# Filler matmuls on the tensor engine in the first two pipeline steps of the attention phase

A Trainium2 kernel in raw Bass, reviewed for correctness before it was run.

## The reference

~~~python
import numpy as np
import jax
import jax.numpy as jnp
def _softmax(x, axis=-1):
    return jax.nn.softmax(x, axis=axis)
def _gelu(x):
    return jax.nn.gelu(x, approximate=True)
def _silu(x):
    return jax.nn.silu(x)
def _sigmoid(x):
    return jax.nn.sigmoid(x)
def _layernorm(x, axis=-1, eps=1e-05):
    m = jnp.mean(x, axis=axis, keepdims=True)
    v = jnp.var(x, axis=axis, keepdims=True)
    return (x - m) / jnp.sqrt(v + eps)
def _scatter_add(tgt, idx, src, axis=0):
    return tgt.at[idx].add(src)
def _segment_sum(src, seg, n):
    return jax.ops.segment_sum(src, seg, n)
kernel_name = 'mk_seq_postln_d1_jaxref_r8_28d36d'
def setup_inputs(seed: int=0):
    np.random.seed(seed)
    _w = jnp.asarray
    def _L0_attn_setup():
        import jax, jax.numpy as jnp
        import numpy as np
        N, L, D, A, F, B = (4, 512, 128, 128, 512, 8)
        EPS_LN = 1e-06
        EPS_Z = 1e-06
        def _layernorm(x, scale, bias):
            m = jnp.mean(x, axis=-1, keepdims=True)
            v = jnp.mean(jnp.square(x - m), axis=-1, keepdims=True)
            return (x - m) * jax.lax.rsqrt(v + EPS_LN) * scale + bias
        def _block(x, p):
            Wq, bq, Wk, bk, Wv, bv, Wo, bo, ln1_s, ln1_b, Wf1, bf1, Wf2, bf2, ln2_s, ln2_b = p
            residual = x
            q = jnp.einsum('nld,da->nla', x, Wq) + bq
            k = jnp.einsum('nld,da->nla', x, Wk) + bk
            v = jnp.einsum('nld,da->nla', x, Wv) + bv
            Q = jax.nn.elu(q) + 1.0
            K = jax.nn.elu(k) + 1.0
            KV = jnp.einsum('nsh,nsh->nh', K, v)
            Ksum = jnp.sum(K, axis=1)
            Z = 1.0 / (Q * Ksum[:, None, :] + EPS_Z)
            V = Q * KV[:, None, :] * Z
            attn = jax.nn.gelu(jnp.einsum('nla,ad->nld', V, Wo) + bo)
            x = _layernorm(attn + residual, ln1_s, ln1_b)
            residual = x
            h = jax.nn.gelu(jnp.einsum('nld,df->nlf', x, Wf1) + bf1)
            ff = jax.nn.gelu(jnp.einsum('nlf,fd->nld', h, Wf2) + bf2)
            x = _layernorm(ff + residual, ln2_s, ln2_b)
            return (x, None)
        key = jax.random.key(seed)
        ks = jax.random.split(key, 10)
        s = 0.02
        x = jax.random.normal(ks[0], (N, L, D), dtype=jnp.float32)
        Wq = jax.random.normal(ks[1], (B, D, A), dtype=jnp.float32) * s
        Wk = jax.random.normal(ks[2], (B, D, A), dtype=jnp.float32) * s
        Wv = jax.random.normal(ks[3], (B, D, A), dtype=jnp.float32) * s
        Wo = jax.random.normal(ks[4], (B, A, D), dtype=jnp.float32) * s
        Wf1 = jax.random.normal(ks[5], (B, D, F), dtype=jnp.float32) * s
        Wf2 = jax.random.normal(ks[6], (B, F, D), dtype=jnp.float32) * s
        return {'x': x, 'Wq': Wq, 'bq': jnp.zeros((B, A), jnp.float32), 'Wk': Wk, 'bk': jnp.zeros((B, A), jnp.float32), 'Wv': Wv, 'bv': jnp.zeros((B, A), jnp.float32), 'Wo': Wo, 'bo': jnp.zeros((B, D), jnp.float32), 'ln1_s': jnp.ones((B, D), jnp.float32), 'ln1_b': jnp.zeros((B, D), jnp.float32), 'Wf1': Wf1, 'bf1': jnp.zeros((B, F), jnp.float32), 'Wf2': Wf2, 'bf2': jnp.zeros((B, D), jnp.float32), 'ln2_s': jnp.ones((B, D), jnp.float32), 'ln2_b': jnp.zeros((B, D), jnp.float32)}
    _L0_attn_in = _L0_attn_setup()
    def _L0_ffn_setup():
        import jax, jax.numpy as jnp
        import numpy as np
        EPS_LN = 1e-05
        EPS_GATE = 1e-08
        def layer_norm(x, gamma, beta):
            mu = jnp.mean(x, axis=-1, keepdims=True)
            var = jnp.mean(jnp.square(x - mu), axis=-1, keepdims=True)
            return (x - mu) * jax.lax.rsqrt(var + EPS_LN) * gamma + beta
        key = jax.random.key(seed)
        ks = jax.random.split(key, 8)
        B, S, D, E, H = (4, 512, 128, 4, 256)
        s_in = 1.0 / np.sqrt(D)
        s_h = 1.0 / np.sqrt(H)
        return {'h': jax.random.normal(ks[0], (B, S, D), dtype=jnp.float32), 'router_w': jax.random.uniform(ks[1], (E, D), jnp.float32, -s_in, s_in), 'rn_g': jnp.ones((D,), jnp.float32), 'rn_b': jnp.zeros((D,), jnp.float32), 'w1': jax.random.uniform(ks[2], (E, D, H), jnp.float32, -s_in, s_in), 'ln_g': jnp.ones((E, H), jnp.float32), 'ln_b': jnp.zeros((E, H), jnp.float32), 'w2': jax.random.uniform(ks[3], (E, H, D), jnp.float32, -s_h, s_h), 'on_g': jnp.ones((D,), jnp.float32), 'on_b': jnp.zeros((D,), jnp.float32)}
    _L0_ffn_in = _L0_ffn_setup()
    _d = {'L0_attn_x': _L0_attn_in['x'], 'L0_attn_Wq': _L0_attn_in['Wq'], 'L0_attn_bq': _L0_attn_in['bq'], 'L0_attn_Wk': _L0_attn_in['Wk'], 'L0_attn_bk': _L0_attn_in['bk'], 'L0_attn_Wv': _L0_attn_in['Wv'], 'L0_attn_bv': _L0_attn_in['bv'], 'L0_attn_Wo': _L0_attn_in['Wo'], 'L0_attn_bo': _L0_attn_in['bo'], 'L0_attn_ln1_s': _L0_attn_in['ln1_s'], 'L0_attn_ln1_b': _L0_attn_in['ln1_b'], 'L0_attn_Wf1': _L0_attn_in['Wf1'], 'L0_attn_bf1': _L0_attn_in['bf1'], 'L0_attn_Wf2': _L0_attn_in['Wf2'], 'L0_attn_bf2': _L0_attn_in['bf2'], 'L0_attn_ln2_s': _L0_attn_in['ln2_s'], 'L0_attn_ln2_b': _L0_attn_in['ln2_b'], 'L0_ffn_router_w': _L0_ffn_in['router_w'], 'L0_ffn_rn_g': _L0_ffn_in['rn_g'], 'L0_ffn_rn_b': _L0_ffn_in['rn_b'], 'L0_ffn_w1': _L0_ffn_in['w1'], 'L0_ffn_ln_g': _L0_ffn_in['ln_g'], 'L0_ffn_ln_b': _L0_ffn_in['ln_b'], 'L0_ffn_w2': _L0_ffn_in['w2'], 'L0_ffn_on_g': _L0_ffn_in['on_g'], 'L0_ffn_on_b': _L0_ffn_in['on_b']}
    _x0 = _d['L0_attn_x']
    _d['L0_attn_x'] = jax.random.normal(jax.random.fold_in(jax.random.key(seed), 1), (2, 2048, 128), dtype=_x0.dtype)
    del _x0
    return _d
def reference(L0_attn_x, L0_attn_Wq, L0_attn_bq, L0_attn_Wk, L0_attn_bk, L0_attn_Wv, L0_attn_bv, L0_attn_Wo, L0_attn_bo, L0_attn_ln1_s, L0_attn_ln1_b, L0_attn_Wf1, L0_attn_bf1, L0_attn_Wf2, L0_attn_bf2, L0_attn_ln2_s, L0_attn_ln2_b, L0_ffn_router_w, L0_ffn_rn_g, L0_ffn_rn_b, L0_ffn_w1, L0_ffn_ln_g, L0_ffn_ln_b, L0_ffn_w2, L0_ffn_on_g, L0_ffn_on_b):
    def _L0_attn_ref(x, Wq, bq, Wk, bk, Wv, bv, Wo, bo, ln1_s, ln1_b, Wf1, bf1, Wf2, bf2, ln2_s, ln2_b):
        import jax, jax.numpy as jnp
        import numpy as np
        N, L, D, A, F, B = (4, 512, 128, 128, 512, 8)
        EPS_LN = 1e-06
        EPS_Z = 1e-06
        def _layernorm(x, scale, bias):
            m = jnp.mean(x, axis=-1, keepdims=True)
            v = jnp.mean(jnp.square(x - m), axis=-1, keepdims=True)
            return (x - m) * jax.lax.rsqrt(v + EPS_LN) * scale + bias
        def _block(x, p):
            Wq, bq, Wk, bk, Wv, bv, Wo, bo, ln1_s, ln1_b, Wf1, bf1, Wf2, bf2, ln2_s, ln2_b = p
            residual = x
            q = jnp.einsum('nld,da->nla', x, Wq) + bq
            k = jnp.einsum('nld,da->nla', x, Wk) + bk
            v = jnp.einsum('nld,da->nla', x, Wv) + bv
            Q = jax.nn.elu(q) + 1.0
            K = jax.nn.elu(k) + 1.0
            KV = jnp.einsum('nsh,nsh->nh', K, v)
            Ksum = jnp.sum(K, axis=1)
            Z = 1.0 / (Q * Ksum[:, None, :] + EPS_Z)
            V = Q * KV[:, None, :] * Z
            attn = jax.nn.gelu(jnp.einsum('nla,ad->nld', V, Wo) + bo)
            x = _layernorm(attn + residual, ln1_s, ln1_b)
            residual = x
            h = jax.nn.gelu(jnp.einsum('nld,df->nlf', x, Wf1) + bf1)
            ff = jax.nn.gelu(jnp.einsum('nlf,fd->nld', h, Wf2) + bf2)
            x = _layernorm(ff + residual, ln2_s, ln2_b)
            return (x, None)
        params = (Wq, bq, Wk, bk, Wv, bv, Wo, bo, ln1_s, ln1_b, Wf1, bf1, Wf2, bf2, ln2_s, ln2_b)
        out, _ = jax.lax.scan(_block, x, params)
        return out
    def _L0_ffn_ref(h, router_w, rn_g, rn_b, w1, ln_g, ln_b, w2, on_g, on_b):
        import jax, jax.numpy as jnp
        import numpy as np
        EPS_LN = 1e-05
        EPS_GATE = 1e-08
        def layer_norm(x, gamma, beta):
            mu = jnp.mean(x, axis=-1, keepdims=True)
            var = jnp.mean(jnp.square(x - mu), axis=-1, keepdims=True)
            return (x - mu) * jax.lax.rsqrt(var + EPS_LN) * gamma + beta
        D = h.shape[-1]
        h_norm = layer_norm(h, rn_g, rn_b)
        g = jax.nn.softmax(jnp.einsum('bsd,ed->bse', h_norm, router_w), axis=-1)
        top2_w, top2_idx = jax.lax.top_k(g, 2)
        top2_w = top2_w / (jnp.sum(top2_w, axis=-1, keepdims=True) + EPS_GATE)
        hid = jnp.einsum('bsd,edh->bseh', h, w1)
        hid = jax.nn.relu(layer_norm(hid, ln_g, ln_b))
        expert_out = jnp.einsum('bseh,ehd->bsed', hid, w2)
        idx = jnp.broadcast_to(top2_idx[..., None], top2_idx.shape + (D,))
        top2_out = jnp.take_along_axis(expert_out, idx, axis=-2)
        out = jnp.sum(top2_out * top2_w[..., None], axis=-2)
        return layer_norm(out, on_g, on_b)
    x = L0_attn_x
    x = _layernorm(x + _L0_attn_ref(x, L0_attn_Wq, L0_attn_bq, L0_attn_Wk, L0_attn_bk, L0_attn_Wv, L0_attn_bv, L0_attn_Wo, L0_attn_bo, L0_attn_ln1_s, L0_attn_ln1_b, L0_attn_Wf1, L0_attn_bf1, L0_attn_Wf2, L0_attn_bf2, L0_attn_ln2_s, L0_attn_ln2_b), axis=-1)
    x = _layernorm(x + _L0_ffn_ref(x, L0_ffn_router_w, L0_ffn_rn_g, L0_ffn_rn_b, L0_ffn_w1, L0_ffn_ln_g, L0_ffn_ln_b, L0_ffn_w2, L0_ffn_on_g, L0_ffn_on_b), axis=-1)
    return x
_drawn_inputs = setup_inputs
def setup_inputs(seed=0):
    import zlib
    import numpy as np
    out = dict(_drawn_inputs(seed))
    spreads = {'L0_attn_bq': (0.0, 2.0),
     'L0_attn_bk': (0.0, 2.0),
     'L0_attn_bv': (0.0, 0.1),
     'L0_attn_bo': (0.0, 0.1),
     'L0_attn_ln1_s': (1.0, 0.2),
     'L0_attn_ln1_b': (0.0, 0.1),
     'L0_attn_bf1': (0.0, 0.1),
     'L0_attn_bf2': (0.0, 0.1),
     'L0_attn_ln2_s': (1.0, 0.2),
     'L0_attn_ln2_b': (0.0, 0.1),
     'L0_ffn_rn_g': (1.0, 0.2),
     'L0_ffn_rn_b': (0.0, 0.1),
     'L0_ffn_ln_g': (1.0, 0.2),
     'L0_ffn_ln_b': (0.0, 0.1),
     'L0_ffn_on_g': (1.0, 0.2),
     'L0_ffn_on_b': (0.0, 0.1)}
    factors = {'L0_attn_Wq': 64.0, 'L0_attn_Wk': 13.079}
    for name, (base, spread) in spreads.items():
        noise = np.random.default_rng([zlib.crc32(name.encode()), seed]).standard_normal(out[name].shape)
        drawn = base * np.exp(spread * noise) if base else spread * noise
        out[name] = jnp.asarray(drawn.astype(out[name].dtype))
    for name, factor in factors.items():
        out[name] = (out[name] * factor).astype(out[name].dtype)
    return out
~~~

## The kernel before

This version passed the check below.

Parts that the change does not touch are left out, as marked.

~~~python
import itertools
from contextlib import ExitStack
import concourse.bass as bass
from concourse import mybir
P = 128
CH = 512
TILES = CH // P
LAYERS = 8
UNITS = 4 * LAYERS
FB = 4
NPAR = 9 + FB
BQ, BK, BV, BO, S1, B1, S2, B2, BF2, BF1 = range(10)
WCOLS = (4 + 2 * FB) * P
QKV = 3 * P
WO = QKV
WF1 = WO + P
WF2 = WF1 + FB * P
CHUNKS = 8
EXPERTS = 4
H = 256
HB = 2 * EXPERTS
EW = EXPERTS * H
EPS_LN = 1e-6
EPS_OUT = 1e-5
EPS_GATE = 1e-8
TE = TILES * EXPERTS
EPS_Z = 1e-6
ALU = mybir.AluOpType
ACT = mybir.ActivationFunctionType
F32 = mybir.dt.float32
F32R = mybir.dt.float32r
AX = mybir.AxisListType
GELU = ACT.Gelu_apprx_tanh
def build(nc, x_in, w_in, par_in, const_in, w1_in, w2_in, moe_in, row_in, out):
    with ExitStack() as ctx:
        def sb(name, shape, dt=F32):
            return ctx.enter_context(nc.sbuf_tensor(name, shape, dt))
        def sem(name):
            return ctx.enter_context(nc.semaphore(name))
# ... lines 40 to 45 left out
        Q = sb("Q", [P, 8 * CH])
# ... lines 47 to 51 left out
        V = sb("V", [P, 2 * CH])
# ... lines 53 to 58 left out
        wraw = sb("wraw", [P, LAYERS * WCOLS])
        wqkv_h = [sb(f"wqkv_h{n}", [P, QKV], F32R) for n in range(2)]
        wqkv_l = [sb(f"wqkv_l{n}", [P, QKV], F32R) for n in range(2)]
        wf1_h = [sb(f"wf1_h{n}", [P, FB * P], F32R) for n in range(2)]
        wf1_l = [sb(f"wf1_l{n}", [P, FB * P], F32R) for n in range(2)]
        par = sb("par", [P, LAYERS * NPAR])
        bias1 = sb("bias1", [P, LAYERS * NPAR])
        consts = sb("consts", [P, 2 * P])
        cen = sb("cen", [P, P], F32R)
        mean_all = sb("mean_all", [P, P])
        epsz = sb("epsz", [P, 1])
# ... lines 70 to 136 left out
        R = [ctx.enter_context(nc.psum_tensor(f"R{n}", [P, CH], F32)) for n in range(3)]
        O = [ctx.enter_context(nc.psum_tensor(f"O{h}", [P, CH], F32)) for h in "ab"]
        CB = [ctx.enter_context(nc.psum_tensor(f"C{h}", [P, CH], F32)) for h in "ab"]
        SV = ctx.enter_context(nc.psum_tensor("SV", [P, CH], F32))
        K_BANK = (R[0], R[2])
        Q_BANK = (O[0], R[0])
        V_BANK = R[1]
        HIDDEN = (O[0], R[2], R[0], R[1], R[0], R[1], R[0], R[1])
        CENTRED = ((CB[0], CB[1]), (CB[0], R[2]))
        C, L = CB[0], (SV, CB[1])
# ... lines 147 to 183 left out
        var_mm = [sem("var1_mm"), sem("var2_mm")]
        ln_done = [sem("ln1_done"), sem("ln2_done")]
        rs_done = [sem("rs1_done"), sem("rs2_done")]
        norm_done = [sem("norm1_done"), sem("norm2_done")]
# ... lines 188 to 260 left out
        MIXED = (O[1], L[1])
        GATE_STEPS = 19
        MOMENT_STEPS = 6
        PREP_STEPS = 18
        def run_moe(step):
            step(0, 0, True, True, False, False)
            step(0, 1, True, True, True, False)
            step(0, 2, True, True, True, True)
            for it in range(2):
                step(it, 3, True, True, True, True)
                step(it, 4, True, True, True, True)
            step(2, 3, False, True, True, True)
            step(2, 4, False, False, True, True)
            step(2, 5, False, False, False, True)
        def upto_chunk(it, k):
            return it * 2 + (k + 1)
# ... lines 277 to 290 left out
        def _(sp):
            sp.dma_start(wraw[:, 0:QKV], w_in[:, 0:QKV]).then_inc(wqkv_loaded, 16)
            sp.dma_start(x[:, 0:CH], x_in[:, 0:CH]).then_inc(x_loaded[0], 16)
            for c in range(1, 4):
                cols = slice(c * CH, (c + 1) * CH)
                sp.dma_start(x[:, cols], x_in[:, cols]).then_inc(x_loaded[c], 16)
            sp.dma_start(wraw[:, QKV:WCOLS], w_in[:, QKV:WCOLS]).then_inc(wfirst_loaded, 16)
            for c in range(4, 8):
                cols = slice(c * CH, (c + 1) * CH)
# ... lines 300 to 326 left out
        def _(act):
# ... lines 328 to 364 left out
            def log_var(which, u, h):
                act.wait_ge(var_mm[which], upto(u, h))
                after(act, *newer(which, u, h, norm_done))
                nc.scalar.activation(rs[:, half(h)], SV[:, :], ACT.Ln, bias=eps_ln[:, :]).then_inc(ln_done[which], 1)
            def root(which, u, h):
                act.wait_ge(ln_done[which], upto(u, h))
                nc.scalar.activation(rs[:, half(h)], rs[:, half(h)], ACT.Exp, scale=-0.5).then_inc(rs_done[which], 1)
            def gelu_attend(u, h):
# ... lines 373 to 414 left out
            def relu(it, k, m):
                n = upto_chunk(it, k)
                act.wait_ge(expert_mm, (n - 1) * HB + m + 1)
                after(act, expert_out_mm, (n - 1) * TILES)
                nc.scalar.activation(hid[:, m * CH:(m + 1) * CH], R[m % 3][:, :],
                                     ACT.Relu).then_inc(relu_done, 1)
            def norm_mix(it, k):
                n = upto_chunk(it, k)
                act.wait_ge(rstd_done[1], n)
                act.wait_ge(minus_mean_done[1], n)
                for t in range(TILES):
                    o = mix[:, par_tile(k, t)]
                    nc.scalar.activation(o, o, ACT.Identity, bias=minus_mean[1][:, t:t + 1],
                                         scale=rstd[1][:, t:t + 1]).then_inc(mix_normed, 1)
            def norm_sum(it, k):
                n = upto_chunk(it, k)
                act.wait_ge(rstd_done[2], n)
                act.wait_ge(minus_mean_done[2], n)
                after(act, out_stored, 16 * (n - 1))
                for t in range(TILES):
                    nc.scalar.activation(result[:, par_tile(k, t)], mix[:, par_tile(k, t)], ACT.Identity,
                                         bias=minus_mean[2][:, t:t + 1],
                                         scale=rstd[2][:, t:t + 1]).then_inc(result_done, 1)
            def roots_of_hidden(it, k):
                n = upto_chunk(it, k)
                act.wait_ge(square_done, n * TE)
                act.wait_ge(moe_eps_set, 1)
                nc.scalar.activation(hid_var[:, :], hid_var[:, :], ACT.Ln, bias=moe_eps[:, :]).then_inc(hid_ln_done, 1)
                act.wait_ge(hid_ln_done, n)
                after(act, std_split, 3 * (n - 1))
                nc.scalar.activation(hid_std[:, 0:TE], hid_var[:, :], ACT.Exp, scale=0.5).then_inc(hid_std_done, 1)
                after(act, gate_step, (n - 1) * GATE_STEPS)
                nc.scalar.activation(hid_std[:, TE:2 * TE], hid_var[:, :], ACT.Exp, scale=-0.5).then_inc(hid_std_done, 1)
            def exp_logits(it, k):
                n = upto_chunk(it, k)
                act.wait_ge(gate_step, (n - 1) * GATE_STEPS + 4)
                nc.scalar.activation(exps[:, :], logits[:, :], ACT.Exp).then_inc(exps_done, 1)
            def step(s, p, attends, feeds, ends, closes):
                nc.scalar.preload_act_table_set("natural_log_exp_and_others")
                if closes:
                    log_var(1, s - 3, 1)
                    root(1, s - 3, 1)
                if p is not None:
                    exp_k(p, 0)
                    exp_q(p, 0)
                if feeds:
                    log_var(0, s - 1, 0)
                if p is not None:
                    relu_q(p, 0)
                if feeds:
                    root(0, s - 1, 0)
                if attends and s % 2 == 1:
                    log_z(s)
                if feeds:
                    log_var(0, s - 1, 1)
                if p is not None:
                    exp_k(p, 1)
                if ends:
                    square(1, s - 2, 0)
                if feeds:
                    root(0, s - 1, 1)
                if p is not None:
                    exp_q(p, 1)
                    relu_q(p, 1)
                if ends:
                    log_var(1, s - 2, 0)
                if attends and s % 2 == 1:
                    exp_z(s)
                if attends and s % 2 == 0:
                    log_z(s)
                if ends:
                    root(1, s - 2, 0)
                if attends and s % 2 == 0:
                    exp_z(s)
                if s == UNITS + 2:
                    normalised(0, 0)
                    high_x(0, 0)
                if s < UNITS + 2:
                    nc.scalar.preload_act_table_set("gelu_apprx_tanh_and_others")
                if feeds:
                    gelu_hidden(s - 1, 0)
                if ends:
                    gelu_feed(s - 2, 1)
                if feeds:
                    gelu_hidden(s - 1, 1)
                if attends:
                    gelu_attend(s, 0)
                if feeds:
                    gelu_hidden(s - 1, 2)
                if attends:
                    gelu_attend(s, 1)
                if feeds:
                    gelu_hidden(s - 1, 3)
                    gelu_hidden(s - 1, 4)
                    gelu_hidden(s - 1, 5)
                if ends:
                    square(1, s - 2, 1)
                if feeds:
                    gelu_hidden(s - 1, 6)
                if attends:
                    square(0, s, 0)
                if feeds:
                    gelu_feed(s - 1, 0)
                if attends:
                    square(0, s, 1)
                if feeds:
                    gelu_hidden(s - 1, 7)
                if s == UNITS:
                    prepare()
            for u in range(2):
                for h in range(2):
                    exp_k(u, h)
                    exp_q(u, h)
                    relu_q(u, h)
            run(step)
            def step(it, k, enters, routes, mixes, ends):
                for m in range(HB):
                    if mixes:
                        relu(it, k - 1, m)
                    if ends and m == 4:
                        norm_mix(it, k - 2)
                    if enters and m == 6:
                        normalised(it, k + 1)
                if routes:
                    roots_of_hidden(it, k)
                    exp_logits(it, k)
                if enters:
                    high_x(it, k + 1)
                if routes:
                    rows_of_std(it, k)
                if ends:
                    norm_sum(it, k - 2)
            run_moe(step)
        @block.tensor
        def _(pe):
            pe.wait_ge(consts_set, 3)
            def product(bank, w_h, w_l, a_h, a_l):
                nc.tensor.matmul(bank, w_h, a_h, start=True, stop=False)
                nc.tensor.matmul(bank, w_h, a_l, start=False, stop=False)
                return nc.tensor.matmul(bank, w_l, a_h, start=False, stop=True)
            def project(s, u, h, which):
                l = u // 4
                if u < 4:
                    pe.wait_ge(first_low, upto(u, h))
                else:
                    pe.wait_ge(xl_done[1], upto(u - 4, h))
                pe.wait_ge(wqkv_set, l + 1)
                if which == "K":
                    j, bank = 1, K_BANK[h]
                    if h == 0 and s >= 2:
                        pe.wait_ge(hid_done, hid_upto(s - 2, 6))
                    elif h == 0:
                        after(pe, reluq_done, upto(u - 1, 1))
                    elif s >= 3:
                        pe.wait_ge(norm_done[1], upto(s - 3, 1))
                    else:
                        after(pe, K_done, upto(u - 1, 1))
                elif which == "Q":
                    j, bank = 0, Q_BANK[h]
                    if h == 1:
                        pe.wait_ge(K_done, upto(u, 0))
                    elif s >= 2:
                        pe.wait_ge(gelu_done[1], upto(s - 2, 0))
                    elif s == 1:
                        pe.wait_ge(gelu_done[0], upto(0, 0))
                    else:
                        after(pe, reluq_done, upto(u - 1, 0))
                else:
                    j, bank = 2, V_BANK
                    if h == 0 and s >= 2:
                        pe.wait_ge(hid_done, hid_upto(s - 2, 7))
                    else:
                        after(pe, KV_done, upto(u, h) - 1)
                w = slice(j * P, (j + 1) * P)
                product(bank[:, :], wqkv_h[l % 2][:, w], wqkv_l[l % 2][:, w], xr_h[:, ring(u, h)],
                        xr_l[:, ring(u, h)]).then_inc(kvq_mm, 1)
            def attend_out(s, h, p):
                pe.wait_ge(V_done, upto(s, h))
                if s == 0:
                    pe.wait_ge(wfirst_loaded, 16)
                if h == 0 and s > 0:
                    pe.wait_ge(hid_done, hid_upto(s - 1, 0))
                elif h == 0:
                    pe.wait_ge(reluq_done, upto(p, 0))
                elif s > 1:
                    pe.wait_ge(gelu_done[1], upto(s - 2, 1))
                elif s == 1:
                    pe.wait_ge(gelu_done[0], upto(0, 1))
                nc.tensor.matmul(O[h][:, :], raw(s // 4, WO, P), V[:, half(h)], start=True,
                                 stop=True).then_inc(wo_mm, 1)
            def hidden(u, m, p):
                l, h, j = u // 4, m // FB, m % FB
                s = u + 1
                pe.wait_ge(xl_done[0], upto(u, h))
                pe.wait_ge(wf_set, l + 1)
                if m >= 4:
                    pe.wait_ge(hid_done, hid_upto(u, m - 2))
                elif m == 0:
                    if p is not None:
                        pe.wait_ge(reluq_done, upto(p, 0))
                    else:
                        pe.wait_ge(gelu_done[1], upto(s - 2, 0))
                elif m == 1:
                    if p is not None:
                        pe.wait_ge(K_done, upto(p, 1))
                    elif s >= 3:
                        pe.wait_ge(norm_done[1], upto(s - 3, 1))
                    else:
                        pe.wait_ge(hid_done, hid_upto(u - 1, 1))
                elif p is not None:
                    pe.wait_ge((reluq_done, KV_done)[m - 2], upto(p, 1))
                else:
                    pe.wait_ge(hid_done, hid_upto(u - 1, m + 4))
                w = slice(j * P, (j + 1) * P)
                product(HIDDEN[m][:, :], wf1_h[l % 2][:, w], wf1_l[l % 2][:, w], x1_h[:, ring(u, h)],
                        x1_l[:, ring(u, h)]).then_inc(wf1_mm, 1)
            def feed_out(u, m):
                h, j = m // FB, m % FB
                if j == 0 and u + 1 < UNITS:
                    pe.wait_ge(gelu_done[0], upto(u + 1, h))
                elif j == 0 and h == 1:
                    pe.wait_ge(gelu_done[1], upto(u - 1, 1))
                pe.wait_ge(hid_done, hid_upto(u, m))
                mm = nc.tensor.matmul(O[h][:, :], raw(u // 4, WF2 + j * P, P), hid[:, m * CH:(m + 1) * CH],
                                      start=(j == 0), stop=(j == FB - 1))
                if j == FB - 1:
                    mm.then_inc(wf2_mm, 1)
            def centre(which, u, h):
                pe.wait_ge(yl_done[which], upto(u, h))
                if h == 0:
                    after(pe, *newer(which, u, 0, norm_done))
                elif which == 0:
                    after(pe, norm_done[0], upto(u - 1, 1))
                elif u + 1 < UNITS:
                    pe.wait_ge(hid_done, hid_upto(u + 1, 1))
                else:
                    pe.wait_ge(norm_done[1], upto(u - 1, 1))
                c = CENTRED[which][h]
                nc.tensor.matmul(c[:, :], cen[:, :], y_h[:, half(h)], start=True, stop=False)
                nc.tensor.matmul(c[:, :], cen[:, :], y_l[:, half(h)], start=False,
                                 stop=True).then_inc(centre_mm[which], 1)
            def variance(which, u, h):
                pe.wait_ge(sq_done[which], upto(u, h))
                if h == 1:
                    pe.wait_ge(ln_done[which], upto(u, 0))
                elif which == 0:
                    after(pe, ln_done[1], upto(u - 2, 1))
                else:
                    after(pe, *newer(1, u, 1, ln_done))
                nc.tensor.matmul(SV[:, :], mean_all[:, :], sq[:, half(2 * which + h)], start=True,
                                 stop=True).then_inc(var_mm[which], 1)
            def prepare():
                pe.wait_ge(moe_loaded, 16 * 6)
                pe.wait_ge(prep, 6)
                pe.wait_ge(hid_done, FB * 2 * UNITS)
                pe.wait_ge(gelu_done[1], upto(UNITS - 1, 0))
                for m in range(HB):
                    mm = nc.tensor.transpose(R[m // 4][:, tile(m % 4)], w1c[:, tile(m)], ident)
                    if m % 4 == 3:
                        mm.then_inc(prep_mm, 1)
                pe.wait_ge(prep_copied, 2)
                for m in range(HB):
                    mm = nc.tensor.matmul(O[0][:, tile(m // 2)], w1ct[:, tile(m)], w1ct[:, tile(m)],
                                          start=(m % 2 == 0), stop=(m % 2 == 1))
                mm.then_inc(prep_mm, 1)
                nc.tensor.matmul(R[0][:, 0:EXPERTS], rn_b_all[:, :], moe_small[:, 2:2 + EXPERTS], start=True,
                                 stop=True).then_inc(prep_mm, 1)
            def turn_std(it, k):
                n = upto_chunk(it, k)
                pe.wait_ge(std_split, 3 * n)
                if n == 1:
                    pe.wait_ge(ln_done[1], 2 * UNITS)
                else:
                    pe.wait_ge(std_rows_done, n - 1)
                for t in range(TILES):
                    mm = nc.tensor.transpose(L[0][0:3 * EXPERTS, tile(t)],
                                             std_parts[:, 3 * EXPERTS * t:3 * EXPERTS * (t + 1)], ident)
                mm.then_inc(std_turned, 1)
            def turn_z(it, k):
                n = upto_chunk(it, k)
                pe.wait_ge(z_done, n)
                if n == 1:
                    pe.wait_ge(norm_done[1], 2 * UNITS)
                else:
                    pe.wait_ge(xe_l_done, n - 1)
                for t in range(TILES):
                    mm = nc.tensor.transpose(C[:, tile(t)], z[:, par_tile(k, t)], ident)
                mm.then_inc(zt_mm, 1)
            def turn_x(it, k):
                n = upto_chunk(it, k)
                pe.wait_ge(xt_done, n * TILES)
                for t in range(TILES):
                    mm = nc.tensor.transpose(C[:, tile(t)], xt[:, par_tile(k, t)], ident)
                mm.then_inc(xe_mm, 1)
            def expert_hidden(it, k, m):
                n = upto_chunk(it, k)
                last = (n - 1) * HB
                if m >= 3:
                    pe.wait_ge(relu_done, last + m - 2)
                else:
                    after(pe, relu_done, last + (-1, 0, -2)[m])
                w = tile(m)
                c = half(k % 2)
                nc.tensor.matmul(R[m % 3][:, :], w1_h[:, w], xe_h[:, c], start=True, stop=False)
                nc.tensor.matmul(R[m % 3][:, :], w1_h[:, w], xe_l[:, c], start=False, stop=False)
                nc.tensor.matmul(R[m % 3][:, :], w1_l[:, w], xe_h[:, c], start=False, stop=False)
                pe.wait_ge(std_rows_done, n)
                nc.tensor.matmul(R[m % 3][:, :], b_rows[:, w], std_rows, start=False,
                                 stop=True).then_inc(expert_mm, 1)
            def route(it, k):
                n = upto_chunk(it, k)
                pe.wait_ge(xe_l_done, n)
                pe.wait_ge(square_done, n * TE)
                for t in range(TILES):
                    o = O[0][:, t * EXPERTS:(t + 1) * EXPERTS]
                    nc.tensor.matmul(o, xe_h[:, par_tile(k, t)], rw_h[:, :], start=True, stop=False)
                    nc.tensor.matmul(o, xe_l[:, par_tile(k, t)], rw_h[:, :], start=False, stop=False)
                    mm = nc.tensor.matmul(o, xe_h[:, par_tile(k, t)], rw_l[:, :], start=False, stop=True)
                mm.then_inc(router_mm, 1)
            def gram(it, k, t):
                n = upto_chunk(it, k)
                pe.wait_ge(xe_l_done, n)
                if t == 0:
                    after(pe, gate_step, (n - 2) * GATE_STEPS + 1)
                else:
                    pe.wait_ge(square_done, (n - 1) * TE + t * EXPERTS)
                nc.tensor.matmul(O[0][:, :], xe_h[:, par_tile(k, t)], gram_h, start=True, stop=False)
                nc.tensor.matmul(O[0][:, :], xe_l[:, par_tile(k, t)], gram_h, start=False, stop=False)
                nc.tensor.matmul(O[0][:, :], xe_h[:, par_tile(k, t)], gram_l, start=False,
                                 stop=True).then_inc(gram_mm, 1)
            def expert_out(it, k, t):
                n = upto_chunk(it, k)
                pe.wait_ge(relu_done, n * HB)
                after(pe, mix_done, ((n - 1) * TILES + t - 1) * EXPERTS)
                for m in range(HB):
                    mm = nc.tensor.matmul(MIXED[t % 2][:, tile(m // 2)], hid[:, tile(t, m * CH)], w2[:, tile(m)],
                                          start=(m % 2 == 0), stop=(m % 2 == 1))
                mm.then_inc(expert_out_mm, 1)
            def step(s, p, attends, feeds, ends, closes):
                if ends:
                    feed_out(s - 2, 4)
                if p is not None:
                    project(s, p, 0, "K")
                    project(s, p, 0, "Q")
                if feeds:
                    variance(0, s - 1, 0)
                if ends:
                    feed_out(s - 2, 5)
                if p is not None:
                    project(s, p, 0, "V")
                if feeds:
                    variance(0, s - 1, 1)
                if p is not None:
                    project(s, p, 1, "K")
                if ends:
                    centre(1, s - 2, 0)
                if p is not None:
                    project(s, p, 1, "Q")
                    project(s, p, 1, "V")
                if ends:
                    variance(1, s - 2, 0)
                    feed_out(s - 2, 6)
                    feed_out(s - 2, 7)
                if feeds:
                    hidden(s - 1, 0, p)
                    hidden(s - 1, 1, p)
                    hidden(s - 1, 2, p)
                    hidden(s - 1, 3, p)
                if s == UNITS + 2:
                    turn_z(0, 0)
                    turn_x(0, 0)
                if attends:
                    attend_out(s, 0, p)
                    attend_out(s, 1, p)
                if feeds:
                    feed_out(s - 1, 0)
                    hidden(s - 1, 4, p)
                    feed_out(s - 1, 1)
                    hidden(s - 1, 5, p)
                if ends:
                    centre(1, s - 2, 1)
                if feeds:
                    hidden(s - 1, 6, p)
                    feed_out(s - 1, 2)
                if attends:
                    centre(0, s, 0)
                if feeds:
                    feed_out(s - 1, 3)
                if attends:
                    centre(0, s, 1)
                if feeds:
                    hidden(s - 1, 7, p)
                if ends:
                    variance(1, s - 2, 1)
                if s == UNITS:
                    prepare()
            for u in range(2):
                for h in range(2):
                    for which in "KQV":
                        project(-1, u, h, which)
            run(step)
            pe.wait_ge(prep, PREP_STEPS)
            def step(it, k, enters, routes, mixes, ends):
                for m in range(HB):
                    if mixes:
                        expert_hidden(it, k - 1, m)
                    if routes and m % 2 == 0:
                        gram(it, k, m // 2)
                    if enters and m == 1:
                        turn_z(it, k + 1)
                if routes:
                    route(it, k)
                if enters:
                    turn_x(it, k + 1)
                if mixes:
                    expert_out(it, k - 1, 0)
                if routes:
                    turn_std(it, k)
                if mixes:
                    expert_out(it, k - 1, 1)
                    expert_out(it, k - 1, 2)
                    expert_out(it, k - 1, 3)
            run_moe(step)
        @block.vector
        def _(dve):
            nc.vector.memset(epsz[:, :], EPS_Z).then_inc(eps_set, 1)
            nc.vector.memset(eps_ln[:, :], EPS_LN).then_inc(eps_set, 1)
            nc.vector.memset(mean_all[:, :], 1.0 / P).then_inc(consts_set, 1)
            def split_qkv_first():
                dve.wait_ge(wqkv_loaded, 16)
                nc.vector.tensor_copy(wqkv_h[0][:, :], raw(0, 0, QKV)).then_inc(wqkv_high, 1)
                dve.wait_ge(wqkv_high, 1)
                nc.vector.tensor_tensor(wqkv_l[0][:, :], raw(0, 0, QKV), wqkv_h[0][:, :].bitcast(F32),
                                        ALU.subtract).then_inc(wqkv_set, 1)
            def split_f_first():
                dve.wait_ge(wfirst_loaded, 16)
                nc.vector.tensor_copy(wf1_h[0][:, :], raw(0, WF1, FB * P)).then_inc(wf_high, 1)
                dve.wait_ge(wf_high, 1)
                nc.vector.tensor_tensor(wf1_l[0][:, :], raw(0, WF1, FB * P), wf1_h[0][:, :].bitcast(F32),
                                        ALU.subtract).then_inc(wf_set, 1)
            def split_first(c):
                u, h = c // 2, c % 2
                dve.wait_ge(x_loaded[c], 16)
                after(dve, kvq_mm, 3 * upto(u - 2, h))
                nc.vector.tensor_copy(xr_h[:, ring(u, h)], x[:, chunk(u, h)]).then_inc(first_high, 1)
            def min_k(u, h):
                n = upto(u, h)
                dve.wait_ge(expk_done, n)
                nc.vector.tensor_scalar(expk[:, half(h)], expk[:, half(h)], 1.0, None,
                                        ALU.min).then_inc(mink_done, 1)
            def make_k(u, h):
                c = 2 * (u % 4) + h
                dve.wait_ge(mink_done, upto(u, h))
                nc.vector.scalar_tensor_tensor(out=Kt[:, half(h)], in0=K_BANK[h][:, :], scalar=param(u // 4, BK, bias1),
                                               in1=expk[:, half(h)], op0=ALU.add, op1=ALU.max,
                                               accum_out=ksp[:, c:c + 1]).then_inc(K_done, 1)
            def k_by_v(u, h):
                n = upto(u, h)
                c = 2 * (u % 4) + h
                dve.wait_ge(kvq_mm, 3 * n)
                dve.wait_ge(K_done, n)
                nc.vector.scalar_tensor_tensor(out=Kt[:, half(h)], in0=V_BANK[:, :], scalar=param(u // 4, BV),
                                               in1=Kt[:, half(h)], op0=ALU.add, op1=ALU.mult,
                                               accum_out=kvp[:, c:c + 1]).then_inc(KV_done, 1)
            def sums(u):
                b = u % 4 // 2
                dve.wait_ge(KV_done, upto(u, 1))
                nc.vector.tensor_reduce(ks[:, b:b + 1], ksp[:, 4 * b:4 * b + 4], AX.X, ALU.add).then_inc(sums_done, 1)
                nc.vector.tensor_reduce(kv[:, b:b + 1], kvp[:, 4 * b:4 * b + 4], AX.X, ALU.add).then_inc(sums_done, 1)
            def min_q(u, h):
                dve.wait_ge(expq_done, upto(u, h))
                nc.vector.tensor_scalar(expq[:, half(h)], expq[:, half(h)], 1.0, 1.0, ALU.min,
                                        ALU.subtract).then_inc(minq_done, 1)
            def make_q(u, h):
                n = upto(u, h)
                dve.wait_ge(minq_done, n)
                dve.wait_ge(reluq_done, n)
                nc.vector.scalar_tensor_tensor(out=Q[:, chunk(u, h)], in0=expq[:, half(h)], scalar=1.0,
                                               in1=reluq[:, half(h)], op0=ALU.add,
                                               op1=ALU.add).then_inc(Q_done, 1)
            def attend(u, h):
                b = u % 4 // 2
                dve.wait_ge(rz_done, u + 1)
                dve.wait_ge(sums_done, 2 * (u // 2 + 1))
                after(dve, wo_mm, upto(u - 1, h))
                nc.vector.scalar_tensor_tensor(out=V[:, half(h)], in0=Q[:, chunk(u, h)], scalar=kv[:, b:b + 1],
                                               in1=rz[:, half(h)], op0=ALU.mult,
                                               op1=ALU.mult).then_inc(V_done, 1)
            def sum_y(which, u, h):
                g = y[which][:, half(h)]
                dve.wait_ge(gelu_done[which], upto(u, h))
                if which == 0 and u < 4:
                    nc.vector.tensor_tensor(g, g, x[:, chunk(u, h)], ALU.add).then_inc(y_done[0], 1)
                else:
                    t = (x[:, chunk(u, h)], x1[:, ring(u, h)])[which]
                    b = param(u // 4 - 1, B2) if which == 0 else param(u // 4, B1)
                    nc.vector.scalar_tensor_tensor(out=g, in0=t, scalar=b, in1=g, op0=ALU.add,
                                                   op1=ALU.add).then_inc(y_done[which], 1)
            def high_y(which, u, h):
                dve.wait_ge(y_done[which], upto(u, h))
                after(dve, *newer(which, u, h, centre_mm))
                nc.vector.tensor_copy(y_h[:, half(h)], y[which][:, half(h)]).then_inc(yh_done[which], 1)
            def low_y(which, u, h):
                dve.wait_ge(yh_done[which], upto(u, h))
                nc.vector.tensor_tensor(y_l[:, half(h)], y[which][:, half(h)], y_h[:, half(h)].bitcast(F32),
                                        ALU.subtract).then_inc(yl_done[which], 1)
            def entered(which, u, h):
                return (x1[:, ring(u, h)], x[:, chunk(u, h)])[which]
            def normalise(which, u, h):
# ... lines 924 to 949 left out
            EH = "p (e h) -> p e h"
# ... lines 951 to 993 left out
            Z, MIX, SUM = range(3)
# ... lines 995 to 1269 left out
            dve.wait_ge(consts_loaded, 32)
            nc.vector.tensor_copy(cen[:, :], consts[:, P:2 * P]).then_inc(consts_set, 1)
            dve.wait_ge(consts_set, 3)
            for u in range(2):
# ... lines 1274 to 1310 left out
        def _(pool):
# ... lines 1312 to 1319 left out
            def split_weights(l):
                pool.wait_ge(wrest_loaded[l - 1], 16)
                if l >= 2:
                    pool.wait_ge(kvq_mm, 3 * upto(4 * (l - 2) + 3, 1))
                nc.gpsimd.tensor_copy(wqkv_h[l % 2][:, :], raw(l, 0, QKV)).then_inc(wqkv_high, 1)
                pool.wait_ge(wqkv_high, l + 1)
                nc.gpsimd.tensor_tensor(wqkv_l[l % 2][:, :], raw(l, 0, QKV), wqkv_h[l % 2][:, :].bitcast(F32),
                                        ALU.subtract).then_inc(wqkv_set, 1)
                if l >= 2:
# ... lines 1329 to 1376 left out
def kernel(**inputs):
# ... lines 1378 to 1405 left out
    args = [nc.dram_tensor(k + "_dram", v.shape, F32, kind="ExternalInput").ap() for k, v in arrays.items()]
    out = nc.dram_tensor("out_dram", (x.shape[1], P), F32, kind="ExternalOutput").ap()
# ... lines 1408 to 1411 left out
~~~

## The change

The tensor engine sits idle in places during steps 0 and 1, while the pipeline is still filling, and its clock can drop as a result. The change adds a helper `fill(n)` that issues `n` matmuls whose results nobody uses, taking `cen` and `wqkv_h[0]` as operands and the `SV` bank as output. Two batches go into step 0 and one into step 1. The step 1 batch follows a wait on `ln_done[0]`, so the variances held in `SV` have been consumed before they are overwritten.

~~~diff
--- before.py
+++ after.py
@@ -551,8 +551,11 @@
             def product(bank, w_h, w_l, a_h, a_l):
                 nc.tensor.matmul(bank, w_h, a_h, start=True, stop=False)
                 nc.tensor.matmul(bank, w_h, a_l, start=False, stop=False)
                 return nc.tensor.matmul(bank, w_l, a_h, start=False, stop=True)
+            def fill(n):
+                for _ in range(n):
+                    nc.tensor.matmul(SV[:, 0:QKV], cen[:, :], wqkv_h[0][:, :], start=True, stop=True)
             def project(s, u, h, which):
                 l = u // 4
                 if u < 4:
                     pe.wait_ge(first_low, upto(u, h))
@@ -768,19 +771,26 @@
                     project(s, p, 1, "K")
                 if ends:
                     centre(1, s - 2, 0)
                 if p is not None:
+                    if s == 0:
+                        fill(15)
                     project(s, p, 1, "Q")
                     project(s, p, 1, "V")
                 if ends:
                     variance(1, s - 2, 0)
                     feed_out(s - 2, 6)
                     feed_out(s - 2, 7)
+                if s == 1:
+                    pe.wait_ge(ln_done[0], upto(0, 1))
+                    fill(14)
                 if feeds:
                     hidden(s - 1, 0, p)
                     hidden(s - 1, 1, p)
                     hidden(s - 1, 2, p)
                     hidden(s - 1, 3, p)
+                if s == 0:
+                    fill(14)
                 if s == UNITS + 2:
                     turn_z(0, 0)
                     turn_x(0, 0)
                 if attends:
~~~

## The check

The check is the build for the chip, then a run in the instruction-level simulator with its race detector on. The run must end, and the outputs must be finite and agree with the reference within bounds. The ways it can end:

A. it passes
B. a data race: two accesses to the same memory (SBUF, PSUM or DRAM) that nothing orders, a PSUM bank conflict among them
C. a semaphore race: a wait that different increments can meet, or an increment or clear that is not ordered with a wait and can change what the wait sees
D. deadlock or hang: instructions wait on each other for ever, whether the build finds the cycle, the simulator stops, or the run times out
E. NaN or inf turns up in an output or on the way
F. wrong values: finite, but they differ from the reference by more than the check allows
G. a read of memory that was never written or still holds another tile's data, or an access out of bounds
H. the build refuses the kernel: no space, an operand or instruction that the hardware rules do not allow, or a check of the builder such as low-precision accumulation
I. the chip stops the program with an error

## The review, before the run

**SV in step 0.** Both batches write `SV[:, 0:QKV]`. The first use of the bank is `variance(0, 0, 0)` in step 1, since `feeds` concerns unit `s - 1`. `log_var` reads only after `act.wait_ge(var_mm[which], upto(u, h))`, and `var_mm` is raised by a later matmul on the same engine. The Trainium skill's TensorE page says matmuls start and complete in program order, so the fills have landed by then. `variance` uses `start=True` over all 512 columns, so no filler value survives.

**SV in step 1.** Before the batch, the tensor engine has issued `variance(0, 0, 0)` and `variance(0, 0, 1)`. Their readers raise `ln_done[0]` to 1 and then 2. The new wait is `upto(0, 1)`, which is 2, so both reads are finished. Units 1 and up have not issued a variance, and `variance(1, ...)` starts with `ends` in step 2. ACT is the only other engine using this bank now; `turn_std` uses it much later. This also closes the PSUM bank collision.

**Write after write.** The fills overwrite one another with no wait between them. `product` already writes one bank three times in a row on the strength of engine order.

**Deadlock from the new wait.** In step 1, ACT reaches `log_var(0, 0, 1)` after `exp_k`, `exp_q` and `relu_q` of half 0, the first `log_var` and `root`, and `log_z(1)`. The matmuls these need were issued before the wait. No gelu on a hidden result precedes that point. `hidden(0, 2, p)` already waited for `reluq_done` at `upto(p, 1)`, which ACT raises after `log_var(0, 0, 1)`. So the wait adds no new cycle.

**Operands.** `cen` is F32R, written by `nc.vector.tensor_copy(cen[:, :], ...)`; the engine opens with `pe.wait_ge(consts_set, 3)`. `wqkv_h[0]` is F32R, and the initial `project` calls waited for `wqkv_set`. The shapes are a 128×128 stationary and a 128×384 moving operand. The output is 1536 bytes, inside one 2 KiB bank. `start=True, stop=True` leaves no group open.

**wqkv_h[0] rewritten: the least trusted place.** `split_weights(2)` on the pool engine overwrites `wqkv_h[0]`. Its guard is `pool.wait_ge(kvq_mm, 3 * upto(4 * (l - 2) + 3, 1))`, which is 24. Count 24 is reached by `project(1, 3, 1, "V")`, and the step 1 batch is issued after that matmul. The guard therefore no longer covers every read of the buffer. Any protection must come from earlier pool work.

The same function goes on to a second `if l >= 2`, ahead of the `wf1` halves. That presumably waits for the hidden matmuls of unit 3, which run in step 4. If the pool also makes the low parts behind `xl_done`, it must make unit 3's first, or that wait could never be met. Those low parts depend on later variances, which the tensor engine issues after the fill. The chain is fill, `var_mm`, ACT, normalisation, pool, rewrite.

The DVE code shows `split_first` raising only `first_high`, with no counterpart for `first_low`. That points to the pool doing the subtractions, and probably the later ones too. If the pool instead ran through the layers freely, the fill's read and the copy would be unordered. The pool's step order is not shown, so this stays the main risk.

**Semaphores.** `fill` increments nothing, so no count moves. `ln_done[0]` is raised only by ACT, in order.

**Numerics.** No result of `fill` is read, so outputs are unchanged.

Chances: A 74%, B 19%, C 1%, D 2%, E 1%, F 1%, G 1%, H 1%, I 0%.

Forecast: A.

## The result

The version failed with a data race.

~~~text
RaceCondition: Single-core race (core 0)
WRITE(wqkv_h0) without proper synchronization with prior op READ(wqkv_h0) which is PE instruction #123, but this WRITE is only synchronized with PE instructions through #109.
Prior Instruction I-3716 :  PE Matmult out=[dt.float32@SV_set:[[512, 128], [1, 384]]] in=[dt.float32r@wqkv_h0_set:[[384, 128], [1, 384]], dt.float32r@cen_set:[[128, 128], [1, 128]]] start_tensor_calc=True stop_tensor_calc=True tile_size=(128, 128) tile_position=(0, 0) 
Current Instruction I-13304 :  PL TensorCopy wait:S[kvq_mm]>=24 out=[dt.float32r@wqkv_h0_set:[[384, 128], [1, 384]]] in=[dt.float32@wraw_set+3072:[[12288, 128], [1, 384]]]  update:S[wqkv_high]++1
~~~

## The repair

A later version passed the same check. Against the failing version:

~~~diff
--- before.py
+++ after.py
@@ -546,21 +546,21 @@
                     norm_sum(it, k - 2)
             run_moe(step)
         @block.tensor
         def _(pe):
             pe.wait_ge(consts_set, 3)
             def product(bank, w_h, w_l, a_h, a_l):
                 nc.tensor.matmul(bank, w_h, a_h, start=True, stop=False)
                 nc.tensor.matmul(bank, w_h, a_l, start=False, stop=False)
                 return nc.tensor.matmul(bank, w_l, a_h, start=False, stop=True)
-            def fill(n):
+            def fill(n, w):
                 for _ in range(n):
-                    nc.tensor.matmul(SV[:, 0:QKV], cen[:, :], wqkv_h[0][:, :], start=True, stop=True)
+                    nc.tensor.matmul(SV[:, 0:QKV], cen[:, :], w[:, 0:QKV], start=True, stop=True)
             def project(s, u, h, which):
                 l = u // 4
                 if u < 4:
                     pe.wait_ge(first_low, upto(u, h))
                 else:
                     pe.wait_ge(xl_done[1], upto(u - 4, h))
                 pe.wait_ge(wqkv_set, l + 1)
                 if which == "K":
                     j, bank = 1, K_BANK[h]
@@ -767,35 +767,36 @@
                     project(s, p, 0, "V")
                 if feeds:
                     variance(0, s - 1, 1)
                 if p is not None:
                     project(s, p, 1, "K")
                 if ends:
                     centre(1, s - 2, 0)
                 if p is not None:
                     if s == 0:
-                        fill(15)
+                        fill(15, wqkv_h[0])
                     project(s, p, 1, "Q")
                     project(s, p, 1, "V")
                 if ends:
                     variance(1, s - 2, 0)
                     feed_out(s - 2, 6)
                     feed_out(s - 2, 7)
                 if s == 1:
                     pe.wait_ge(ln_done[0], upto(0, 1))
-                    fill(14)
+                    pe.wait_ge(wf_set, 1)
+                    fill(14, wf1_h[0])
                 if feeds:
                     hidden(s - 1, 0, p)
                     hidden(s - 1, 1, p)
                     hidden(s - 1, 2, p)
                     hidden(s - 1, 3, p)
                 if s == 0:
-                    fill(14)
+                    fill(14, wqkv_h[0])
                 if s == UNITS + 2:
                     turn_z(0, 0)
                     turn_x(0, 0)
                 if attends:
                     attend_out(s, 0, p)
                     attend_out(s, 1, p)
                 if feeds:
                     feed_out(s - 1, 0)
                     hidden(s - 1, 4, p)
~~~

## Why

**The fault.** The helper reads a weight buffer that another engine rewrites:

`nc.tensor.matmul(SV[:, 0:QKV], cen[:, :], wqkv_h[0][:, :], start=True, stop=True)`

The rewriter is the pool engine, in `split_weights`: `nc.gpsimd.tensor_copy(wqkv_h[l % 2][:, :], raw(l, 0, QKV))`. The tool shows its source at `wraw_set+3072`. `WCOLS` is 12 × 128 = 1536, so 3072 is the start of layer 2, and 2 % 2 selects `wqkv_h[0]`.

For `l = 2` the printed guard is `pool.wait_ge(kvq_mm, 3 * upto(4 * (l - 2) + 3, 1))`, which is the `>=24` in the message. It was sized for the last real reader. Four units of two halves make 24 projections, the last being `project(1, 3, 1, "V")` in step 1. `fill` raises no semaphore, and its step 1 batch stands after that projection, so count 24 says nothing about it.

**The tool's numbers.** Count the tensor engine's matmuls from 1, taking `p = s + 2` and no `feeds` in step 0 or `ends` before step 2 (the body of `run` is not printed):

- Projections before `run`: 12 × 3 = 36.
- Step 0: six projections (18) and `fill(15)` reach 69. `fill(14)` reaches 83, two `attend_out` reach 85, and two `centre` calls of two matmuls reach 89.
- Step 1: K and Q reach 95, a variance 96, V 99, a variance 100, K 103, then Q and V 109.
- `fill(14)` takes 110 to 123.

So #109 is the matmul that brings `kvq_mm` to 24, and #123 is the last filler of step 1. Both agree with the report. It also shows that no earlier wait of the pool ordered the copy after anything later than #109.

The added `pe.wait_ge(ln_done[0], upto(0, 1))` protects `SV`. It also holds the fillers back on ScalarE, while the `kvq_mm` guard opens without them.

The step 0 batches are safe. They precede the 24th increment on an engine that completes matmuls in program order.

**The repair.** The curing line is `fill(14, wf1_h[0])`, with `fill` taking the buffer as a parameter: the uncovered read of `wqkv_h[0]` is gone. The new buffer brings two duties:

- `pe.wait_ge(wf_set, 1)` keeps the fillers from reading `wf1_h[0]` before `split_f_first` has written it. `hidden` has the same wait, but only afterwards.
- `wf1_h[0]` must not be rewritten early. `split_weights` has a second `if l >= 2:` after the `wqkv` writes, whose body is not printed. A wait there on layer 0's last hidden matmuls would cover the fillers, because those matmuls come later on the tensor engine. The clean run supports this.

This removes the conflict rather than hiding it. The slice `w[:, 0:QKV]` is needed because `wf1_h[0]` is 512 columns wide. The two calls `fill(15, wqkv_h[0])` and `fill(14, wqkv_h[0])` read what they read before and have no part in the cure.

**Not settled.** The evidence does not show what the pool does before `split_weights(2)`, nor the wording of its second guard. A higher `kvq_mm` count in the first guard, reached only by a projection after the fillers, might also order the copy (not run).

## On a chip

By the code, the outputs would probably be unharmed: the fillers could read a mixture of layer 0 and layer 2 weights, but their results go to `SV`, which `variance` overwrites with `start=True`, and nothing reads them in between. Nothing shown rules the overlap out: the Trainium skill's architecture page calls unsynchronised concurrent access to the same memory a real hazard and says that the engines synchronise only through semaphores. No chip run is shown.

## The review in hindsight

The review found the exact fault and chose another letter. It computed the guard as 24, placed the step 1 batch after `project(1, 3, 1, "V")`, and wrote "The guard therefore no longer covers every read of the buffer." It then gave B 19% and forecast A.

The step that went wrong was leaning on the rescue: "If the pool also makes the low parts behind `xl_done`, it must make unit 3's first, or that wait could never be met." This rested on two unprinted things: a guess that the pool "probably" makes the later low parts, and a presumed wait on the hidden matmuls of unit 3. The report rules out the result, since nothing ordered the copy past #109. The pool's step order is left out, so the guess could not be tested.

The printed code still favoured the other weighting. The second `if l >= 2:` stands after both `wqkv` writes, so it cannot itself hold the copy back. The explicit guard, tight to the last projection, was the only ordering in view between that buffer's rewrite and the tensor engine, and the change had added a read past it.

The findings on `SV`, the new wait and the step 0 batches stand.

## What to carry to other kernels

When a change adds a reader to a buffer that is reused, find the next writer and recount its guard: a wait sized for the old last reader does not cover a new read issued after it, least of all one that raises no semaphore. Throwaway work counts as well, because the race detector judges the read even when nobody uses the result. On the tensor engine, whose matmuls complete in program order, check whether the new read can stand before the increment that the writer waits for, or can use a buffer whose rewrite waits on something later in that order, and check that this buffer has already been written.
